# A change to a kernel

A Trainium2 kernel in Tile. Each change is traced through the code before it is run; then its result is given, and at the end why.

## The inputs

From the reference program:

~~~python
kernel_name = 'mk_sandwich_d1_jaxref_r4_050e3d'
_drawn_inputs = setup_inputs
def setup_inputs(seed: int=0):
    np.random.seed(seed)
    _w = jnp.asarray
    def _L0_attn_setup():
        import jax, jax.numpy as jnp
        import numpy as np
        H = 1024
        D = H // 4
        key = jax.random.key(seed)
        k1, k2, k3, k4, k5 = jax.random.split(key, 5)
        x = jax.random.normal(k1, (4, 1024, H), dtype=jnp.float32)
        s_in = 1.0 / np.sqrt(H)
        Wqkv = jax.random.normal(k2, (H, 3 * D), dtype=jnp.float32) * s_in
        bqkv = jax.random.normal(k3, (3 * D,), dtype=jnp.float32) * 0.01
        Wo = jax.random.normal(k4, (D, H), dtype=jnp.float32) * (1.0 / np.sqrt(D))
        bo = jax.random.normal(k5, (H,), dtype=jnp.float32) * 0.01
        return {'x': x, 'Wqkv': Wqkv, 'bqkv': bqkv, 'Wo': Wo, 'bo': bo}
    _L0_attn_in = _L0_attn_setup()
    def _L0_ffn_setup():
        import jax, jax.numpy as jnp
        import numpy as np
        D = 1024
        F = 2752
        B, S = (4, 512)
        key = jax.random.key(seed)
        k_x, k_g, k_u, k_d = jax.random.split(key, 4)
        scale = 0.02
        return {'x': jax.random.normal(k_x, (B, S, D), dtype=jnp.float32), 'W_gate': jax.random.normal(k_g, (F, D), dtype=jnp.float32) * scale, 'W_up': jax.random.normal(k_u, (F, D), dtype=jnp.float32) * scale, 'W_down': jax.random.normal(k_d, (D, F), dtype=jnp.float32) * scale}
    _L0_ffn_in = _L0_ffn_setup()
    _d = {'L0_attn_x': _L0_attn_in['x'], 'L0_attn_Wqkv': _L0_attn_in['Wqkv'], 'L0_attn_bqkv': _L0_attn_in['bqkv'], 'L0_attn_Wo': _L0_attn_in['Wo'], 'L0_attn_bo': _L0_attn_in['bo'], 'L0_ffn_W_gate': _L0_ffn_in['W_gate'], 'L0_ffn_W_up': _L0_ffn_in['W_up'], 'L0_ffn_W_down': _L0_ffn_in['W_down']}
    _x0 = _d['L0_attn_x']
    _d['L0_attn_x'] = jax.random.normal(jax.random.fold_in(jax.random.key(seed), 1), (1, 2048, 1024), dtype=_x0.dtype)
    del _x0
    return _d
def setup_inputs(seed=0):
    import zlib
    import numpy as np
    out = dict(_drawn_inputs(seed))
    spreads = {}
    factors = {}
    for name, (base, spread) in spreads.items():
        noise = np.random.default_rng([zlib.crc32(name.encode()), seed]).standard_normal(out[name].shape)
        drawn = base * np.exp(spread * noise) if base else spread * noise
        out[name] = jnp.asarray(drawn.astype(out[name].dtype))
    for name, factor in factors.items():
        out[name] = (out[name] * factor).astype(out[name].dtype)
    return out
~~~

## The kernel

This version passes the check below.

~~~python
from contextlib import ExitStack
import concourse.bass as bass
import concourse.tile as tile
from concourse import mybir
from concourse.masks import make_identity
from concourse._compat import with_exitstack
F32 = mybir.dt.float32
F32R = mybir.dt.float32r
AF = mybir.ActivationFunctionType
ALU = mybir.AluOpType
AX = mybir.AxisListType
PSUM = bass.MemoryType.PSUM
P = 128
T = 2048
C = 1024
D = 256
F = 2752
NT = T // P
NC_ = C // P
G = 512
NG = T // G
TB = G // P
FB = F // P
FR = F - FB * P
NKB = T // P
EPS = 1e-5
NPAIR = 10
HS = ("A11", "A12", "A22", "S1", "S2", "S3", "S4")
@with_exitstack
def block_kernel(ctx, tc, x, wqk, wv, bqk, bv, wo, bo, wgu, wlast, wd, out):
    nc = tc.nc
    def pool(name, side=None, **kw):
        return tc.alloc_tile_pool(name=name, bufs=1, side=side, reuse_waits="tile", **kw)
    def tl(p, shape, dt, name):
        return p.tile(shape, dt, tag=name, name=name, bufs=1)
    cpool = pool("const")
    ident = tl(cpool, [P, P], F32, "ident")
    make_identity(nc, ident)
    bqk_s = tl(cpool, [P, 4], F32, "bqk_s")
    bv_s = tl(cpool, [P, D], F32, "bv_s")
    bo_s = tl(cpool, [P, C], F32, "bo_s")
    mhalf = tl(cpool, [P, 16], F32, "mhalf")[:, 0:1]
    nc.vector.memset(mhalf, -0.5)
    ys = [tl(cpool, [P, 32], F32, f"ys{i}") for i in range(2 * TB)]
    NSM = 8
    small = [tl(cpool, [P, 32], F32, f"small{i}") for i in range(NSM)]
    small_n = [0]
    def small_tile():
        small_n[0] += 1
        return small[small_n[0] % NSM]
    bank_pool = pool("banks", space=PSUM)
    bank = [tl(bank_pool, [P, 512], F32, f"bank{i}") for i in range(8)]
    dram = ctx.enter_context(tc.tile_pool(name="dram", bufs=1, space=bass.MemoryType.DRAM))
    q_d = [tl(dram, [P, 2, G], F32, f"q_d{g}") for g in range(NG)]
    xT_d = [tl(dram, [C, G], F32, f"xT_d{g}") for g in range(NG)]
    at_d = [tl(dram, [P, C], F32, f"at_d{t}") for t in range(NT)]
    x1_d = [tl(dram, [P, C], F32, f"x1_d{t}") for t in range(NT)]
    hd = [[{n: tl(dram, [P, 512], F32, f"hd{s}_{p}_{n}") for n in HS} for p in range(NPAIR)] for s in range(2)]
    xs_d = [[tl(dram, [P, C], F32, f"xs_d{c}_{k}") for k in range(2)] for c in range(NC_ // 2)]
    td = [{n: tl(dram, [P, 512], F32, f"td{p}_{n}") for n in ("T1", "T2", "T3", "T4")} for p in range(NPAIR)]
    hr_d = [[tl(dram, [P, 512], F32, f"hr_d{s}_{k}") for k in range(2)] for s in range(2)]
    hl_d = [[tl(dram, [FR, 512], F32, f"hl_d{s}_{k}") for k in range(2)] for s in range(2)]
    a1 = tl(cpool, [P, 8, 2, 512], F32R, "a1")
    a2 = tl(cpool, [P, 8, 2, 512], F32R, "a2")
    f4 = [tl(cpool, [P, C], F32, f"f4_{i}") for i in range(5)]
    f2p = [tl(cpool, [P, C], F32, f"f2p{i}") for i in range(2)]
    f2 = [f2p[i // 2][:, (i % 2) * 512 : (i % 2) * 512 + 512] for i in range(4)] + [tl(cpool, [P, 512], F32, "f2_4")]
    rpool = pool("right", side="right")
    kx = tl(rpool, [P, 8, 2, 512], F32R, "kx")
    wvo = tl(rpool, [P, 4, 2, 512], F32R, "wvo")
    qa = tl(rpool, [P, 2, 2, 512], F32R, "qa")
    def slot(t, i):
        return t[:, i, :, :]
    def f32(ap):
        return ap.bitcast(F32)
    def split(hi, lo, src, lo_engine=None):
        nc.scalar.copy(hi, src)
        (lo_engine or nc.vector).tensor_tensor(lo, src, f32(hi), ALU.subtract)
    def norm_stats(halves, pin=None):
        s = small_tile()
        for i, h in enumerate(halves):
            b = nc.vector.bn_stats(s[:, 6 * i : 6 * i + 6], h)
            if pin:
                pin(b)
        nc.vector.bn_aggr(s[:, 12:14], s[:, 0:12])
        nc.vector.tensor_scalar(s[:, 14:15], s[:, 13:14], EPS, None, ALU.add)
        nc.gpsimd.tensor_tensor(s[:, 15:16], s[:, 14:15], mhalf, ALU.pow)
        return s[:, 12:13], s[:, 15:16], s
    def norm_rows(t, scalar):
        m, r, s = norm_stats([t[:, 0:512], t[:, 512:1024]])
        if scalar:
            nc.gpsimd.tensor_scalar(s[:, 16:17], m, r, -1.0, ALU.mult, ALU.mult)
            nc.scalar.activation(t, t, AF.Identity, bias=s[:, 16:17], scale=r)
        else:
            nc.vector.tensor_scalar(t, t, m, r, ALU.subtract, ALU.mult)
    def transpose_rows(t, dst, tb, banks):
        for hf in range(2):
            b = banks[hf]
            for j in range(4):
                cb = 4 * hf + j
                nc.tensor.transpose(b[:, j * P : (j + 1) * P], t[:, cb * P : (cb + 1) * P], ident)
            src = b.rearrange("p (j t) -> p j t", j=4)
            cols = slice(tb * P, (tb + 1) * P)
            split(dst[:, 4 * hf : 4 * hf + 4, 0, cols], dst[:, 4 * hf : 4 * hf + 4, 1, cols], src)
    def mm3(o, w, m, first, last):
        nc.tensor.matmul(o, w[0], m[0], start=first, stop=False)
        nc.tensor.matmul(o, w[0], m[1], start=False, stop=False)
        nc.tensor.matmul(o, w[1], m[0], start=False, stop=last)
    def kT(d, g):
        return slot(kx, 4 * d + g)
    vt = a1.rearrange("p a b c -> p (a b c)").rearrange("p (k h d) -> p k h d", h=2, d=D)
    xin, wraw, qst = f4[0:4], [f4[4], f2p[1]], f2[0:2]
    vst = [f2[4][:, 0:D], f2[4][:, D:]]
    wv_s = wvo.rearrange("p a b c -> p (a b c)").rearrange("p (k h d) -> p k h d", h=2, d=D)
    wqk_pool = pool("wqk", side="right")
    wqk_s = [tl(wqk_pool, [P, 8, 2, P], F32R, f"wqk{i}") for i in range(4)]
    x0_pool = pool("x0")
    xT = [tl(x0_pool, [P, 8, 2, G], F32R, "xT0"), a2]
    def load_x(t):
        nc.sync.dma_start(xin[t % TB], x[t * P : (t + 1) * P, :])
    raw_n = [0]
    WARM = 28
    def load_wqk(i):
        r = wraw[raw_n[0] % 2].rearrange("p (c f) -> p c f", f=P)
        raw_n[0] += 1
        nc.scalar.dma_start(r, wqk[i])
        split(wqk_s[i][:, :, 0, :], wqk_s[i][:, :, 1, :], r)
    def load_wv(i):
        r = wraw[raw_n[0] % 2].rearrange("p (c f) -> p c f", f=D)
        raw_n[0] += 1
        nc.scalar.dma_start(r, wv[:, 4 * i : 4 * i + 4, :])
        split(wv_s[:, 4 * i : 4 * i + 4, 0, :], wv_s[:, 4 * i : 4 * i + 4, 1, :], r)
    def prep1(t, banks):
        r = xin[t % TB]
        norm_rows(r, False)
        transpose_rows(r, xT[(t // TB) % 2], t % TB, banks)
        if t + TB < NT:
            load_x(t + TB)
    def qk(g, i, b):
        xg = xT[g % 2]
        for c in range(8):
            mm3(b, (wqk_s[i][:, c, 0, :], wqk_s[i][:, c, 1, :]), (xg[:, c, 0, :], xg[:, c, 1, :]), c == 0, c == 7)
        if i < 2 or g == 0:
            dst = kT(i, g) if i < 2 else qa[:, i - 2, :, :]
            nc.scalar.activation(dst[:, 0, :], b, AF.Identity, bias=bqk_s[:, i : i + 1])
            nc.vector.scalar_tensor_tensor(dst[:, 1, :], b, bqk_s[:, i : i + 1], f32(dst[:, 0, :]), ALU.add, ALU.subtract)
        else:
            s = qst[i % 2]
            nc.scalar.activation(s, b, AF.Identity, bias=bqk_s[:, i : i + 1])
            nc.sync.dma_start(q_d[g][:, i - 2, :], s)
    def v_block(g, tb, b):
        xg = xT[g % 2]
        cols = slice(tb * P, (tb + 1) * P)
        for c in range(8):
            nc.tensor.matmul(b, xg[:, c, 0, cols], wv_s[:, c, :, :].rearrange("p a f -> p (a f)"), start=(c == 0), stop=False)
            nc.tensor.matmul(b[:, D:], xg[:, c, 1, cols], wv_s[:, c, 0, :], start=False, stop=(c == 7))
        k = g * TB + tb
        s = vst[tb % 2]
        nc.vector.tensor_tensor(s, b[:, :D], bv_s, ALU.add)
        nc.vector.tensor_tensor(s, b[:, D:], s, ALU.add)
        split(vt[:, k, 0, :], vt[:, k, 1, :], s)
    for _ in range(WARM):
        nc.tensor.transpose(bank[5][:, 0:P], ident, ident)
    load_x(0)
    load_wv(0)
    load_x(1)
    load_wv(1)
    load_x(2)
    load_x(3)
    nc.scalar.dma_start(bv_s, bv.partition_broadcast(P))
    nc.scalar.dma_start(bqk_s, bqk)
    for tb in range(TB):
        prep1(tb, (bank[2 * (tb % 2)], bank[2 * (tb % 2) + 1]))
        load_wqk(tb)
        v_block(0, tb, bank[6 + tb % 2])
    nc.scalar.dma_start(bo_s, bo.partition_broadcast(P))
    qraw = f4[4].rearrange("p (d q) -> p d q", d=2)
    pair = [(f4[0], f4[1]), (f4[2], f4[3]), (f2p[0], f2p[1])]
    wo_s = wvo.rearrange("p a b c -> p (a b c)").rearrange("p (d h c) -> p d h c", d=2, h=2)
    pT = [a2[:, 4 * i : 4 * i + 4, :, :].rearrange("p a b c -> p (a b c)").rearrange("p (k h q) -> p k h q", h=2, q=P) for i in range(2)]
    o_s = [f2[4][:, 0:D], f2[4][:, D:]]
    EARLY = 2 * TB
    def q_load(g):
        nc.sync.dma_start(qraw, q_d[g])
        split(qs[g % 2][:, :, 0, :], qs[g % 2][:, :, 1, :], qraw)
    def scores(i, j):
        cols = slice((i % TB) * P, (i % TB + 1) * P)
        q = qs[(i // TB) % 2]
        for d in range(2):
            k = kT(d, j)
            mm3(bank[j], (q[:, d, 0, cols], q[:, d, 1, cols]), (k[:, 0, :], k[:, 1, :]), d == 0, d == 1)
        nc.vector.tensor_reduce(ys[i % 4][:, j : j + 1], bank[j], AX.X, ALU.max)
    def softmax(i):
        s = ys[i % 4]
        nc.vector.tensor_reduce(s[:, 4:5], s[:, 0:4], AX.X, ALU.max)
        nc.vector.tensor_scalar(s[:, 5:6], s[:, 4:5], -1.0 / 16.0, None, ALU.mult)
        for j in range(4):
            nc.scalar.activation(p_s[:, j * 512 : j * 512 + 512], bank[j], AF.Exp, bias=s[:, 5:6], scale=1.0 / 16.0, accum_out=s[:, 8 + j : 9 + j])
        nc.vector.tensor_reduce(s[:, 12:13], s[:, 8:12], AX.X, ALU.add)
        nc.vector.reciprocal(s[:, 13:14], s[:, 12:13])
    def turn(i, j):
        b = bank[(4, 7)[j % 2]]
        for n in range(4):
            k = 4 * j + n
            nc.tensor.transpose(b[:, n * P : (n + 1) * P], p_s[:, k * P : (k + 1) * P], ident)
        d = pT[i % 2][:, 4 * j : 4 * j + 4, :, :]
        split(d[:, :, 0, :], d[:, :, 1, :], b.rearrange("p (n q) -> p n q", n=4))
    def attend(i):
        b = bank[6]
        p = pT[i % 2]
        for k in range(NKB):
            nc.tensor.matmul(b, p[:, k, 0, :], vt[:, k, :, :].rearrange("p h d -> p (h d)"), start=(k == 0), stop=False)
            nc.tensor.matmul(b[:, D:], p[:, k, 1, :], vt[:, k, 0, :], start=False, stop=(k == NKB - 1))
        o = o_s[i % 2]
        nc.scalar.copy(o, b[:, :D])
        nc.vector.tensor_tensor(o, b[:, D:], o, ALU.add)
    def turn_o(i):
        b = bank[5][:, 0:D]
        for d in range(2):
            nc.tensor.transpose(b[:, d * P : (d + 1) * P], o_s[i % 2][:, d * P : (d + 1) * P], ident)
        split(oTs[i % 2][:, :, 0, :], oTs[i % 2][:, :, 1, :], b.rearrange("p (d q) -> p d q", d=2))
    def proj(i):
        a = pair[i % 3][0] if i < EARLY else f4[i % 2]
        oT = oTs[i % 2]
        for h, b in ((1, bank[5]), (0, bank[7])):
            cols = slice(h * 512, h * 512 + 512)
            for d in range(2):
                mm3(b, (oT[:, d, 0, :], oT[:, d, 1, :]), (wo_s[:, d, 0, cols], wo_s[:, d, 1, cols]), d == 0, d == 1)
            nc.vector.scalar_tensor_tensor(a[:, cols], b, ys[i % 4][:, 13:14], bo_s[:, cols], ALU.mult, ALU.add)
        if i >= EARLY:
            nc.sync.dma_start(at_d[i], a)
    def residual(t, a, xt):
        m, r, s = norm_stats([a[:, 0:512], a[:, 512:1024]], tc.keep_in_program_order if t >= EARLY else None)
        nc.gpsimd.tensor_scalar(s[:, 16:17], m, r, -1.0, ALU.mult, ALU.mult)
        nc.scalar.activation(a, a, AF.Identity, bias=s[:, 16:17], scale=r)
        (nc.gpsimd if t >= EARLY else nc.vector).tensor_tensor(xt, xt, a, ALU.add)
        nc.sync.dma_start(x1_d[t], xt)
        m, r, s = norm_stats([xt[:, 0:512], xt[:, 512:1024]])
        nc.gpsimd.tensor_scalar(s[:, 16:17], m, r, -1.0, ALU.mult, ALU.mult)
        nc.scalar.activation(a, xt, AF.Identity, bias=s[:, 16:17], scale=r)
    for g in range(NG):
        for i in range(4):
            qk(g, i, bank[4 + i % 2])
            if g + 1 < NG:
                prep1((g + 1) * TB + i, (bank[2 * (i % 2)], bank[2 * (i % 2) + 1]))
        if 0 < g < NG - 1:
            for tb in range(TB):
                v_block(g, tb, bank[6 + tb % 2])
    x0_pool.release()
    wqk_pool.release()
    wpool = pool("w")
    wr = [tl(wpool, [P, C], F32, f"wr{i}") for i in range(2)]
    qb = tl(wpool, [P, 2, 2, 512], F32R, "qb")
    spool = pool("s")
    p_s = tl(spool, [P, T], F32, "p_s")
    oTs = [tl(spool, [P, 2, 2, P], F32R, f"oTs{i}") for i in range(2)]
    xe = tl(spool, [P, C], F32, "xe")
    xpool = pool("xb", side="right")
    xb = tl(xpool, [P, 8, 2, 512], F32R, "xb")
    qs = [qa, qb]
    for j in range(4):
        scores(0, j)
    softmax(0)
    q_load(1)
    for tb in range(TB):
        v_block(NG - 1, tb, bank[6 + tb % 2])
    for d in range(2):
        nc.scalar.dma_start(f4[d], wo[d * P : (d + 1) * P, :])
        split(wo_s[:, d, 0, :], wo_s[:, d, 1, :], f4[d])
    def xpose(t, a, b, banks):
        for hf in range(2):
            o = banks[hf]
            for j in range(4):
                cb = 4 * hf + j
                nc.tensor.transpose(o[:, j * P : (j + 1) * P], a[:, cb * P : (cb + 1) * P], ident)
            s = b[:, hf * 512 : hf * 512 + 512]
            nc.scalar.copy(s, o)
            d = xT_d[t // TB][hf * 512 : hf * 512 + 512, (t % TB) * P : (t % TB + 1) * P]
            nc.sync.dma_start(d.rearrange("(j p) t -> p j t", p=P), s.rearrange("p (j t) -> p j t", j=4))
    def two(t):
        return t.rearrange("p (j n) -> p j n", j=2)
    def by_half(t):
        return t.rearrange("p (j c) h n -> p j c h n", j=2)
    def load_xq(r, g, cb):
        nc.sync.dma_start(two(r), xT_d[g].rearrange("(j c p) t -> c p j t", j=2, p=P)[cb])
    def split_xq(dst, cb, r):
        d = by_half(dst)
        split(d[:, :, cb, 0, :], d[:, :, cb, 1, :], two(r))
    q2 = [qa, qb]
    XQ = {"B11": (xb, 0), "B21": (xb, 4), "T1": (kx, 0), "T3": (kx, 4), "T4": (a1, 0), "B22": (a1, 4)}
    def xq(name, cb):
        if name == "T2":
            return q2[cb // 2][:, cb % 2, :, :]
        t, c = XQ[name]
        return t[:, c + cb, :, :]
    def split_x(name, cb, src):
        d = xq(name, cb)
        split(d[:, 0, :], d[:, 1, :], src)
    L, R = slice(0, 512), slice(512, 1024)
    def sum_x(r1, r2):
        add = lambda o, a, b, op: nc.vector.tensor_tensor(o, a, b, op)
        add(r2[:, R], r2[:, R], r2[:, L], ALU.subtract)
        add(r2[:, L], r2[:, L], r1[:, L], ALU.subtract)
        add(r1[:, L], r2[:, R], r1[:, L], ALU.add)
        add(r1[:, R], r1[:, R], r1[:, L], ALU.subtract)
    def build_x(g, cb, r1, r2):
        load_xq(r1, g, cb)
        load_xq(r2, g + 1, cb)
        split_xq(xb, cb, r1)
        split_x("B22", cb, r2[:, R])
        sum_x(r1, r2)
        split_x("T2", cb, r1[:, L])
        split_xq(kx, cb, r2)
        split_x("T4", cb, r1[:, R])
    pin = tc.keep_in_program_order
    def split_later(dst, src):
        pin(nc.scalar.copy(dst[:, :, 0, :], src))
        pin(nc.vector.tensor_tensor(dst[:, :, 1, :], src, f32(dst[:, :, 0, :]), ALU.subtract))
    def first_load(cb, r1, r2):
        load_xq(r1, 0, cb)
        load_xq(r2, 1, cb)
    def first_sums(cb, r1, r2):
        split_later(by_half(xb)[:, :, cb], two(r1))
        sum_x(r1, r2)
        nc.sync.dma_start(xs_d[cb][0], r1)
        nc.sync.dma_start(xs_d[cb][1], r2)
    class First:
        def __init__(self, dst, halves):
            self.dst, self.halves = dst, halves
        def load(self, r):
            self.r = r
            for h, d in zip((L, R), self.halves):
                nc.sync.dma_start(r[:, h], d)
        def use(self):
            split_later(self.dst, two(self.r))
    t13 = [First(by_half(kx)[:, :, cb], (xs_d[cb][1][:, L], xs_d[cb][1][:, R])) for cb in range(4)]
    t2 = [First(q2[n], (xs_d[2 * n][0][:, L], xs_d[2 * n + 1][0][:, L])) for n in range(2)]
    t4 = [First(by_half(a1)[:, :, cb], (xs_d[cb][0][:, R], xT_d[1][(4 + cb) * P : (5 + cb) * P, :])) for cb in range(4)]
    class Ring:
        def __init__(self, tiles):
            self.idle = list(tiles)
        def get(self):
            return self.idle.pop(0)
        def free(self, t):
            self.idle.append(t)
    flat = lambda t: t.rearrange("p a b c -> p (a b c)")
    slots = Ring([])
    raws = Ring([f4[4], f2p[0], f2p[1], wr[0]])
    raws2 = Ring([])
    class Feeder:
        def __init__(self):
            self.loads, self.preps = [], []
        def pump(self):
            went = True
            while went:
                went = False
                if self.loads and self.loads[0][0]():
                    self.loads.pop(0)[1]()
                    went = True
                if self.preps and self.preps[0][0]():
                    self.preps.pop(0)[1]()
                    went = True
    feed = Feeder()
    class Slot:
        t = None
        def need(self):
            assert self.t is not None
            return self.t
        def done(self):
            slots.free(self.t)
            self.t = None
            feed.pump()
    def w4(t):
        return t.rearrange("p (c h f) -> p c h f", h=2, f=P)
    def d4(t):
        return t.rearrange("p (x h n) -> p x h n", x=2, h=2)
    class Pair:
        def __init__(self, *src):
            self.src = src
            self.s = {}
            one, two_, three, four = Slot(), Slot(), Slot(), Slot()
            self.slot = [one, two_, three, four]
            self.at = {"A11": (one, 0), "A12": (one, 4), "S2": (two_, 0), "S1": (two_, 4), "S3": (three, 0), "S4": (three, 4), "A22": (four, 0)}
        def queue_load(self):
            feed.loads.append((lambda: len(raws.idle) >= 2, self.load))
        def load(self):
            self.r = [raws.get(), raws.get()]
            for r, w in zip(self.r, self.src):
                nc.sync.dma_start(r.rearrange("p (c f) -> p c f", f=P), w)
            self.loaded = True
        loaded = False
        def put(self, slot, src, c0=0):
            if c0 == 0:
                slot.t = slots.get()
            n = src.shape[1] // P
            d = w4(slot.t)[:, c0 : c0 + n]
            split(d[:, :, 0, :], d[:, :, 1, :], src.rearrange("p (c f) -> p c f", f=P))
        def prep(self, i):
            g1, g2 = self.r
            if i == 0:
                self.put(self.slot[0], g1)
            elif i == 1:
                s2 = f2[4]
                nc.vector.tensor_tensor(g1[:, L], g1[:, L], g2[:, L], ALU.subtract)
                nc.vector.tensor_tensor(g2[:, L], g2[:, L], g2[:, R], ALU.add)
                nc.vector.tensor_tensor(s2, g2[:, R], g1[:, L], ALU.subtract)
                nc.vector.tensor_tensor(g1[:, R], g1[:, R], s2, ALU.subtract)
                self.put(self.slot[1], s2)
                self.put(self.slot[1], g2[:, L], 4)
            elif i == 2:
                self.put(self.slot[2], g1)
                raws.free(g1)
            else:
                self.put(self.slot[3], g2[:, R])
                raws.free(g2)
        def queue_prep(self, i):
            feed.preps.append((lambda: self.loaded and len(slots.idle) > 0, lambda: self.prep(i)))
    class Single(Pair):
        def __init__(self, src):
            self.src = src
            self.one = Slot()
            self.at = {"A11": (self.one, 0), "A12": (self.one, 4)}
        def queue_load(self):
            feed.loads.append((lambda: len(raws.idle) >= 1, self.load))
        def load(self):
            self.r = raws.get()
            nc.sync.dma_start(self.r.rearrange("p (c f) -> p c f", f=P), self.src)
            self.loaded = True
        def prep(self, i):
            self.put(self.one, self.r)
            raws.free(self.r)
    class Step:
        def __init__(self, t, s, half=False):
            self.src, self.half = (t, s), half
            self.slot = Slot()
        loaded = False
        def queue(self):
            feed.loads.append((lambda: len(raws.idle) >= 1, self.load))
            feed.preps.append((lambda: self.loaded and len(slots.idle) > 0, self.prep))
        def load(self):
            self.r = r = raws.get()
            t, s = self.src
            if self.half:
                nc.sync.dma_start(r[0:FR, L], t)
                nc.sync.dma_start(r[0:FR, R], s)
                nc.sync.dma_start(r[FR : 2 * FR, R], s)
            else:
                nc.sync.dma_start(r[:, L], t)
                nc.sync.dma_start(r[:, R], s)
            self.loaded = True
        def prep(self):
            self.slot.t = slots.get()
            v, r = d4(self.slot.t), self.r
            if self.half:
                nc.gpsimd.memset(f32(v[FR : 2 * FR, 1, 1, :]), 0.0)
                nc.scalar.copy(v[:, 1, 0, :], r[:, R])
                nc.vector.tensor_tensor(v[0:FR, 1, 1, :], r[0:FR, R], f32(v[0:FR, 1, 0, :]), ALU.subtract)
                split(v[0:FR, 0, 0, :], v[FR : 2 * FR, 0, 0, :], r[0:FR, L])
            else:
                split(v[:, :, 0, :], v[:, :, 1, :], two(r))
            raws.free(r)
    def mmc(o, w, m, first, last, chained, pin=lambda m: m):
        for n, (i, j) in enumerate(((0, 0), (0, 1), (1, 0))):
            one = nc.tensor.matmul(o, w[i], m[j], start=first and n == 0, stop=last and n == 2, skip_group_check=chained)
            if n == 0:
                pin(one)
    def prod(o, w, a, b, first=True):
        slot, c0 = w.at[a]
        v = w4(slot.need())
        for cb in range(4):
            x = xq(b, cb)
            mmc(o, (v[:, c0 + cb, 0, :], v[:, c0 + cb, 1, :]), (x[:, 0, :], x[:, 1, :]), first and cb == 0, cb == 3, not first)
    def add(o, a, b, op=ALU.add):
        nc.vector.tensor_tensor(o, a, b, op)
    def silu(o, a):
        nc.scalar.activation(o, a, AF.Silu)
    def gate_up(s, p, wg, wu, bg, jobs):
        ag, au, cg, cu = bg
        g11, g12, g22, g21, u11, u12, u22 = tmp[0:7]
        job = list(jobs)
        def background():
            if job:
                job.pop(0)()
        def put(name, t):
            nc.sync.dma_start(hd[s][p][name], t)
        prod(ag, wg, "A11", "B11")
        nc.scalar.copy(g11, ag)
        prod(au, wu, "A11", "B11")
        nc.scalar.copy(u11, au)
        background()
        prod(cg, wg, "A12", "B21")
        wg.slot[0].done()
        add(g11, cg, g11)
        silu(g11, g11)
        prod(cu, wu, "A12", "B21")
        wu.slot[0].done()
        add(u11, cu, u11)
        add(g11, g11, u11, ALU.mult)
        put("A11", g11)
        background()
        prod(ag, wg, "S2", "T2", False)
        nc.scalar.copy(g12, ag)
        prod(au, wu, "S2", "T2", False)
        nc.scalar.copy(u12, au)
        prod(cg, wg, "S1", "T1")
        wg.slot[1].done()
        prod(cu, wu, "S1", "T1")
        wu.slot[1].done()
        background()
        prod(ag, wg, "S3", "T3", False)
        nc.scalar.copy(g22, ag)
        add(g22, cg, g22)
        silu(g22, g22)
        prod(au, wu, "S3", "T3", False)
        nc.scalar.copy(u22, au)
        add(u22, cu, u22)
        add(g22, g22, u22, ALU.mult)
        put("A22", g22)
        background()
        prod(ag, wg, "A22", "T4", False)
        wg.slot[3].done()
        silu(g21, ag)
        prod(au, wu, "A22", "T4", False)
        wu.slot[3].done()
        add(g21, au, g21, ALU.mult)
        put("A12", g21)
        prod(cg, wg, "S4", "B22", False)
        wg.slot[2].done()
        add(g12, cg, g12)
        silu(g12, g12)
        prod(cu, wu, "S4", "B22", False)
        wu.slot[2].done()
        add(u12, cu, u12)
        add(g12, g12, u12, ALU.mult)
        add(u22, g12, g22)
        add(u12, g11, g12, ALU.subtract)
        add(u11, u22, g11, ALU.subtract)
        add(g12, g21, u11, ALU.subtract)
        put("S1", u22)
        put("S3", u12)
        put("S2", u11)
        put("S4", g12)
    def gate_up_rest(s, wp, wu, bg):
        ap, au, cp, cu = bg
        g11, g12, g22, g21, u11, u12, u22 = tmp[0:7]
        prod(ap, wp, "A11", "B11")
        nc.scalar.copy(g11, ap)
        prod(au, wu, "A11", "B11")
        nc.scalar.copy(u12, au)
        prod(cp, wp, "A12", "B21")
        wp.slot[0].done()
        add(g11, cp, g11)
        silu(g11, g11)
        prod(cu, wu, "A11", "T1")
        prod(ap, wp, "S2", "T2", False)
        nc.scalar.copy(g12, ap)
        prod(au, wu, "A12", "B21", False)
        add(g11, au, g11, ALU.mult)
        nc.sync.dma_start(hr_d[s][0], g11)
        prod(cp, wp, "S1", "T1")
        wp.slot[1].done()
        prod(cu, wu, "A12", "B22", False)
        wu.one.done()
        add(u12, cu, u12)
        prod(ap, wp, "S3", "T3", False)
        nc.scalar.copy(g22, ap)
        add(u22[:FR, :], cp[FR : 2 * FR, :], g22[FR : 2 * FR, :])
        add(g22[:FR, :], cp[:FR, :], g22[:FR, :])
        silu(g22[:FR, :], g22[:FR, :])
        add(g22[:FR, :], g22[:FR, :], u22[:FR, :], ALU.mult)
        nc.sync.dma_start(hl_d[s][1], g22[:FR, :])
        prod(ap, wp, "A22", "T4", False)
        wp.slot[3].done()
        silu(g21[:FR, :], ap[:FR, :])
        add(g21[:FR, :], ap[FR : 2 * FR, :], g21[:FR, :], ALU.mult)
        nc.sync.dma_start(hl_d[s][0], g21[:FR, :])
        prod(cp, wp, "S4", "B22", False)
        wp.slot[2].done()
        add(g12, cp, g12)
        silu(g12, g12)
        add(g12, g12, u12, ALU.mult)
        nc.sync.dma_start(hr_d[s][1], g12)
    def load_down(p):
        for r, fb in zip(f4[0:2], (p, p + NPAIR)):
            nc.sync.dma_start(r, wd[fb * P : (fb + 1) * P, :])
    def down_weights(p):
        r1, r2 = f4[0:2]
        pin(nc.vector.tensor_tensor(r2[:, R], r2[:, R], r1[:, R], ALU.subtract))
        add(r1[:, R], r1[:, R], r1[:, L], ALU.subtract)
        add(r1[:, L], r2[:, R], r1[:, L])
        add(r2[:, L], r2[:, L], r1[:, L], ALU.subtract)
        for n, t in (("T1", r1[:, R]), ("T3", r2[:, R]), ("T2", r1[:, L]), ("T4", r2[:, L])):
            nc.sync.dma_start(td[p][n], t)
    def wd_half(fb, j):
        return wd[fb * P : fb * P + (P if fb < FB else FR), j * 512 : j * 512 + 512]
    class Down:
        def __init__(self, s):
            def steps(a, t):
                return [Step(t(p), hd[s][p][a]) for p in range(NPAIR)]
            def rest(k, j):
                return [Step(wd_half(2 * NPAIR, j), hr_d[s][k]), Step(wd_half(FB, j), hl_d[s][k], True)]
            p3 = steps("S4", lambda p: wd_half(p + NPAIR, 1))
            self.groups = [
                ("a", True, steps("A11", lambda p: wd_half(p, 0))),
                ("c", True, steps("A12", lambda p: wd_half(p + NPAIR, 0)) + rest(0, 0)),
                ("a", False, steps("S2", lambda p: td[p]["T2"])),
                ("c", True, steps("S1", lambda p: td[p]["T1"])),
                ("a", False, steps("S3", lambda p: td[p]["T3"])),
                ("a", False, steps("A22", lambda p: td[p]["T4"]) + rest(1, 0)),
                ("c", False, p3[:2]),
                ("a", True, rest(1, 1)),
                ("c", False, p3[2:] + rest(0, 1)),
            ]
        def queue(self):
            for _, _, steps in self.groups:
                for st_ in steps:
                    st_.queue()
    def mm_step(o, step, t, first, last, chained, pin=lambda m: m):
        v = d4(step.slot.need())
        cols = slice(t * P, (t + 1) * P)
        if step.half:
            pin(nc.tensor.matmul(o, v[:, 1, 0, cols], v[:, 0, 0, :], start=first, stop=False, skip_group_check=chained))
            nc.tensor.matmul(o, v[:, 1, 1, cols], v[:, 0, 0, :], start=False, stop=last, skip_group_check=chained)
        else:
            mmc(o, (v[:, 1, 0, cols], v[:, 1, 1, cols]), (v[:, 0, 0, :], v[:, 0, 1, :]), first, last, chained, pin)
    LATE = 5
    def run_steps(banks, steps, first, out, job=None, late=0):
        n = len(steps) - late
        for i in range(n):
            for t in range(TB):
                mm_step(banks[t], steps[i], t, first and i == 0, i == len(steps) - 1, not first)
                if i == len(steps) - 1:
                    out(t)
            steps[i].slot.done()
            if job and i % 3 == 2:
                job()
        for t in range(TB) if late else ():
            for i in range(n, len(steps)):
                mm_step(banks[t], steps[i], t, False, i == len(steps) - 1, not first, tc.keep_in_program_order)
            out(t)
        for i in range(n, len(steps)):
            steps[i].slot.done()
    def finish(t, s, yt, spare=None):
        xt_ = raws2.get() if spare is None else spare
        if spare is None:
            nc.sync.dma_start(xt_, x1_d[t])
        nc.vector.bn_aggr(s[:, 12:14], s[:, 0:12])
        nc.vector.tensor_scalar(s[:, 14:15], s[:, 13:14], EPS, None, ALU.add)
        nc.gpsimd.tensor_tensor(s[:, 15:16], s[:, 14:15], mhalf, ALU.pow)
        nc.vector.tensor_scalar(s[:, 16:17], s[:, 12:13], -1.0, None, ALU.mult)
        nc.scalar.activation(yt[:, R], yt[:, R], AF.Identity, bias=s[:, 16:17])
        nc.vector.tensor_scalar(yt[:, L], yt[:, L], s[:, 12:13], None, ALU.subtract)
        for i, h in enumerate((L, R)):
            nc.vector.scalar_tensor_tensor(xt_[:, h], yt[:, h], s[:, 15:16], xt_[:, h], ALU.mult, ALU.add)
            (nc.sync if spare is None or i == 0 else nc.scalar).dma_start(out[t * P : (t + 1) * P, h], xt_[:, h])
        if spare is None:
            raws2.free(xt_)
    def run_down(s, dn, A, B, x1, jobs):
        job = list(jobs)
        def background():
            if job:
                job.pop(0)()
        def stats(k, h):
            nc.vector.bn_stats(ys[k][:, 6 * h : 6 * h + 6], y[k][:, (L, R)[h]])
        def copy(k, h, b):
            nc.scalar.copy(y[k][:, (L, R)[h]], b)
        def onto(k, h, b):
            add(y[k][:, (L, R)[h]], b, y[k][:, (L, R)[h]])
        def after_p1(t):
            copy(t, 0, A[t])
        def after_p2(t):
            onto(t, 0, B[t])
            stats(t, 0)
        def after_p6(t):
            copy(t, 1, A[t])
        def after_p7(t):
            copy(TB + t, 1, A[t])
            onto(TB + t, 1, B[t])
        def after_p4(t):
            copy(TB + t, 0, A[t])
            stats(TB + t, 0)
        def after_rest(t):
            onto(TB + t, 1, A[t])
            stats(TB + t, 1)
            finish((2 * s + 1) * TB + t, ys[TB + t], y[TB + t], x1[TB + t])
        def after_p3(t):
            onto(t, 1, B[t])
            stats(t, 1)
            finish(2 * s * TB + t, ys[t], y[t], x1[t])
        outs = [after_p1, after_p2, after_p6, lambda t: None, after_p7, after_p4, lambda t: None, after_rest, after_p3]
        for i, ((which, first, steps), o) in enumerate(zip(dn.groups, outs)):
            run_steps(A if which == "a" else B, steps, first, o, background, LATE if i == len(outs) - 1 else 0)
        for j in job:
            j()
    X, Y = bank[0:4], bank[4:8]
    half = []
    for s in range(2):
        pairs = [tuple(Pair(wgu[p, m], wgu[p + NPAIR, m]) for m in range(2)) for p in range(NPAIR)]
        rest = Pair(wgu[2 * NPAIR, 0], wlast), Single(wgu[2 * NPAIR, 1])
        dn = Down(s)
        half.append((pairs, rest, dn))
        for wg, wu in pairs:
            wg.queue_load()
            wu.queue_load()
            for i in range(4):
                wg.queue_prep(i)
                wu.queue_prep(i)
        for w in rest:
            w.queue_load()
        wp, wu = rest
        wp.queue_prep(0)
        wu.queue_prep(0)
        for i in range(1, 4):
            wp.queue_prep(i)
        dn.queue()
    room = [(f4[2], f4[3]), (wr[1], xe)]
    for i in range(NT):
        more = i + 1 < NT
        if i % TB == 0 and TB <= i < NT - TB:
            q_load(i // TB + 1)
        turn(i, 0)
        turn(i, 1)
        if more:
            scores(i + 1, 0)
            scores(i + 1, 1)
        turn(i, 2)
        turn(i, 3)
        if more:
            scores(i + 1, 2)
            scores(i + 1, 3)
            softmax(i + 1)
        if i < EARLY:
            nc.sync.dma_start(pair[i % 3][1], x[i * P : (i + 1) * P, :])
        if i > 0:
            turn_o(i - 1)
        if i == NT - 1:
            for f in order[:4]:
                f.use()
        attend(i)
        if i > 0:
            proj(i - 1)
        if 2 <= i < EARLY + 2:
            xpose(i - 2, *pair[(i - 2) % 3], (bank[6], bank[5]))
        if 0 < i <= EARLY:
            residual(i - 1, *pair[(i - 1) % 3])
        cb = i - EARLY - 3
        if 0 <= cb < 4:
            first_sums(cb, *room[cb % 2])
        if 0 <= cb + 1 < 4:
            first_load(cb + 1, *room[(cb + 1) % 2])
        if i == NT - 4:
            feed.pump()
        if i == NT - 2:
            for n in range(2):
                slots.free(flat(a2[:, 2 * n : 2 * n + 2, :, :]))
            feed.pump()
            order = [t2[0], t13[0], t13[1], t13[2], t2[1], t13[3]] + t4
            spare = f4[2], f4[3], wr[1], xe
            for f, r in zip(order, spare):
                f.load(r)
    turn_o(NT - 1)
    proj(NT - 1)
    last = f4[2], f4[3], wr[1], bo_s
    for n in range(4, 8):
        order[n].load(last[n % 4])
    spool.release()
    xipool = pool("xi")
    xi = [tl(xipool, [P, C], F32, f"xi{i}") for i in range(4)]
    y = f4[0:4] + xi
    tmp = [xi[i // 2][:, (i % 2) * 512 : (i % 2) * 512 + 512] for i in range(8)]
    for n in range(2, 4):
        slots.free(flat(a2[:, 2 * n : 2 * n + 2, :, :]))
    for n in range(2):
        slots.free(flat(wvo[:, 2 * n : 2 * n + 2, :, :]))
    feed.pump()
    def late(p):
        return EARLY + p if 0 <= p < NT - EARLY else None
    def first(p):
        if p == 0:
            for n in range(4, 6):
                order[n].use()
                order[n + 4].load(last[n % 4])
    def ahead(p):
        if p == 0:
            for n in range(6, 10):
                order[n].use()
            raws2.free(wr[1])
            raws2.free(bo_s)
        if late(p - 1):
            xpose(late(p - 1), *f4[2:4], Y[0:2])
        if late(p):
            nc.sync.dma_start(f4[2], at_d[late(p)])
            nc.sync.dma_start(f4[3], x[late(p) * P : (late(p) + 1) * P, :])
        down_weights(p)
    def behind(p):
        if p + 1 < NPAIR:
            load_down(p + 1)
        if late(p):
            residual(late(p), *f4[2:4])
    load_down(0)
    for s in range(2):
        pairs, rest, dn = half[s]
        bg, other = (X, Y) if s == 0 else (Y, X)
        for p in range(NPAIR):
            jobs = [] if s else [lambda: first(p), lambda: ahead(p), lambda: behind(p)]
            gate_up(s, p, *pairs[p], bg, jobs)
        gate_up_rest(s, *rest, bg)
        def next_x(cb):
            r1, r2 = raws2.get(), raws2.get()
            build_x(2, cb, r1, r2)
            raws2.free(r1)
            raws2.free(r2)
        if s == 0:
            run_down(s, dn, other, bg, 2 * TB * [None], [lambda cb=cb: next_x(cb) for cb in range(4)])
        else:
            xpool.release()
            x1pool = pool("x1", side="right")
            x1 = [tl(x1pool, [P, C], F32, f"x1_{k}") for k in range(2 * TB)]
            run_down(s, dn, other, bg, x1, [lambda k=k: nc.sync.dma_start(x1[k], x1_d[2 * TB + k]) for k in range(2 * TB)])
    xipool.release()
    wpool.release()
    x1pool.release()
    rpool.release()
    bank_pool.release()
    cpool.release()
def kernel(L0_attn_x, L0_attn_Wqkv, L0_attn_bqkv, L0_attn_Wo, L0_attn_bo, L0_ffn_W_gate, L0_ffn_W_up, L0_ffn_W_down):
    import numpy as np
    import concourse.bacc as bacc
    from concourse.bass_utils import run_bass_kernel_spmd
    def blocks(w):
        return w.reshape(NC_, P, -1, P).transpose(2, 1, 0, 3)
    x, w, b = np.asarray(L0_attn_x), np.asarray(L0_attn_Wqkv), np.asarray(L0_attn_bqkv)
    wgt, wut = np.asarray(L0_ffn_W_gate).T, np.asarray(L0_ffn_W_up).T
    arrays = {
        "x": x.reshape(T, C),
        "wqk": blocks(np.concatenate([w[:, D : 2 * D], w[:, :D]], axis=1)),
        "wv": w[:, 2 * D :].reshape(NC_, P, D).transpose(1, 0, 2),
        "bqk": np.concatenate([b[D : 2 * D], b[:D]]).reshape(4, P).T,
        "bv": b[2 * D :],
        "wo": np.asarray(L0_attn_Wo),
        "bo": np.asarray(L0_attn_bo),
        "wgu": np.stack([blocks(wgt[:, : FB * P]), blocks(wut[:, : FB * P])], axis=1),
        "wlast": blocks(np.concatenate([wgt[:, FB * P :], wut[:, FB * P :]], axis=1))[0],
        "wd": np.asarray(L0_ffn_W_down).T,
    }
    arrays = {n: np.ascontiguousarray(a) for n, a in arrays.items()}
    nc = bacc.Bacc("TRN2", target_bir_lowering=False, num_devices=1, dynamic_dma_scratch_size=2048)
    args = [nc.dram_tensor(n, a.shape, mybir.dt.from_np(a.dtype), kind="ExternalInput").ap() for n, a in arrays.items()]
    out = nc.dram_tensor("out", (T, C), F32, kind="ExternalOutput").ap()
    with tile.TileContext(nc, schedule_with_timeline_sim=True) as tc:
        block_kernel(tc, *args, out)
    r = run_bass_kernel_spmd(nc, [arrays], core_ids=[0])
    return r.results[0]["out"].reshape(x.shape)
~~~

## The check

Each version is built for the chip and then run in the instruction-level simulator with its race detector on. The run must end, and the outputs must be finite and agree with the reference within bounds. A version can fail by a data race, a semaphore race, a deadlock, NaN or inf, wrong values, a read of memory that it has not written, or a refusal by the build. The simulator fills memory that was never written with NaN and refuses most reads of bytes that still belong to an earlier tile. Tile gives a tile its slot at its first write; tiles of one tag take their slots in the order in which the code first writes them, while other ready work may be reordered; a deadlock over slots is found when the kernel is built. The race detector takes semaphore waits and drains, with what follows from them, as order. Queue order serves between TensorE's matmuls and transposes, except in the row-tile case below; on another engine it does not order a compute instruction's write after an earlier compute instruction's read, whatever the distance. It also counts as data races, when nothing orders them, two engines on one PSUM bank and 32-partition quadrant, reads included; two matmuls from different row tiles of one tiling mode into one bank and quadrant; and two Pool instructions in which different Q7 cores both read or both write the same 16 partitions, the cores being counted from each operand's start partition. A wait on an engine's compute instruction covers its earlier compute instructions. Most reads of SBUF or PSUM bytes last written under another tensor's name are refused, padding included.

## Change 1, to the kernel above

~~~diff
--- before.py
+++ after.py
@@ -82,12 +82,16 @@
             b = nc.vector.bn_stats(s[:, 6 * i : 6 * i + 6], h)
             if pin:
                 pin(b)
-        nc.vector.bn_aggr(s[:, 12:14], s[:, 0:12])
-        nc.vector.tensor_scalar(s[:, 14:15], s[:, 13:14], EPS, None, ALU.add)
+        b = nc.vector.bn_aggr(s[:, 12:14], s[:, 0:12])
+        if pin:
+            pin(b)
+        b = nc.vector.tensor_scalar(s[:, 14:15], s[:, 13:14], EPS, None, ALU.add)
+        if pin:
+            pin(b)
         nc.gpsimd.tensor_tensor(s[:, 15:16], s[:, 14:15], mhalf, ALU.pow)
         return s[:, 12:13], s[:, 15:16], s
-    def norm_rows(t, scalar):
-        m, r, s = norm_stats([t[:, 0:512], t[:, 512:1024]])
+    def norm_rows(t, scalar, pin=None):
+        m, r, s = norm_stats([t[:, 0:512], t[:, 512:1024]], pin)
         if scalar:
             nc.gpsimd.tensor_scalar(s[:, 16:17], m, r, -1.0, ALU.mult, ALU.mult)
             nc.scalar.activation(t, t, AF.Identity, bias=s[:, 16:17], scale=r)
@@ -124,15 +128,11 @@
         r = wraw[raw_n[0] % 2].rearrange("p (c f) -> p c f", f=P)
         raw_n[0] += 1
         nc.scalar.dma_start(r, wqk[i])
-        split(wqk_s[i][:, :, 0, :], wqk_s[i][:, :, 1, :], r)
-    def load_wv(i):
-        r = wraw[raw_n[0] % 2].rearrange("p (c f) -> p c f", f=D)
-        raw_n[0] += 1
-        nc.scalar.dma_start(r, wv[:, 4 * i : 4 * i + 4, :])
-        split(wv_s[:, 4 * i : 4 * i + 4, 0, :], wv_s[:, 4 * i : 4 * i + 4, 1, :], r)
+        tc.keep_in_program_order(nc.scalar.copy(wqk_s[i][:, :, 0, :], r))
+        tc.keep_in_program_order(nc.vector.tensor_tensor(wqk_s[i][:, :, 1, :], r, f32(wqk_s[i][:, :, 0, :]), ALU.subtract))
     def prep1(t, banks):
         r = xin[t % TB]
-        norm_rows(r, False)
+        norm_rows(r, False, tc.keep_in_program_order)
         transpose_rows(r, xT[(t // TB) % 2], t % TB, banks)
         if t + TB < NT:
             load_x(t + TB)
@@ -148,31 +148,109 @@
             s = qst[i % 2]
             nc.scalar.activation(s, b, AF.Identity, bias=bqk_s[:, i : i + 1])
             nc.sync.dma_start(q_d[g][:, i - 2, :], s)
-    def v_block(g, tb, b):
+    def v_products(g, tb, b, c0, c1, run, pin=lambda i: i):
         xg = xT[g % 2]
         cols = slice(tb * P, (tb + 1) * P)
-        for c in range(8):
-            nc.tensor.matmul(b, xg[:, c, 0, cols], wv_s[:, c, :, :].rearrange("p a f -> p (a f)"), start=(c == 0), stop=False)
-            nc.tensor.matmul(b[:, D:], xg[:, c, 1, cols], wv_s[:, c, 0, :], start=False, stop=(c == 7))
+        for h, c in [(h, c) for r in range(c0, c1, run) for h in range(2) for c in range(r, r + run)]:
+            if h == 0:
+                pin(nc.tensor.matmul(b, xg[:, c, 0, cols], wv_s[:, c, :, :].rearrange("p a f -> p (a f)"), start=(c == 0), stop=False))
+            else:
+                pin(nc.tensor.matmul(b[:, D:], xg[:, c, 1, cols], wv_s[:, c, 0, :], start=False, stop=(c == 7)))
+    def v_out(g, tb, b, pin=lambda i: i):
         k = g * TB + tb
         s = vst[tb % 2]
-        nc.vector.tensor_tensor(s, b[:, :D], bv_s, ALU.add)
-        nc.vector.tensor_tensor(s, b[:, D:], s, ALU.add)
-        split(vt[:, k, 0, :], vt[:, k, 1, :], s)
-    for _ in range(WARM):
-        nc.tensor.transpose(bank[5][:, 0:P], ident, ident)
-    load_x(0)
-    load_wv(0)
+        pin(nc.vector.tensor_tensor(s, b[:, :D], bv_s, ALU.add))
+        pin(nc.vector.tensor_tensor(s, b[:, D:], s, ALU.add))
+        pin(nc.scalar.copy(vt[:, k, 0, :], s))
+        pin(nc.vector.tensor_tensor(vt[:, k, 1, :], s, f32(vt[:, k, 0, :]), ALU.subtract))
+    def v_block(g, tb, b):
+        v_products(g, tb, b, 0, 8, 1)
+        v_out(g, tb, b)
+    pin = tc.keep_in_program_order
+    L, R = slice(0, 512), slice(512, 1024)
+    nc.sync.dma_start(xin[0][:, L], x[0:P, L])
+    nc.scalar.dma_start(xin[0][:, R], x[0:P, R])
     load_x(1)
-    load_wv(1)
+    for i, r in enumerate(wraw):
+        nc.scalar.dma_start(r.rearrange("p (c f) -> p c f", f=D), wv[:, 4 * i : 4 * i + 4, :])
     load_x(2)
     load_x(3)
     nc.scalar.dma_start(bv_s, bv.partition_broadcast(P))
     nc.scalar.dma_start(bqk_s, bqk)
-    for tb in range(TB):
-        prep1(tb, (bank[2 * (tb % 2)], bank[2 * (tb % 2) + 1]))
-        load_wqk(tb)
-        v_block(0, tb, bank[6 + tb % 2])
+    nc.scalar.copy(ys[0][:, 0:1], mhalf)
+    warm = qa[:, 0, 0, 0:P]
+    nc.scalar.copy(warm, ident)
+    for _ in range(WARM):
+        nc.tensor.matmul(bank[5][:, 0:P], warm, warm, start=True, stop=True)
+    def hi(dst, src):
+        pin(nc.scalar.copy(dst, src))
+    def lo(dst, src, h):
+        pin(nc.vector.tensor_tensor(dst, src, f32(h), ALU.subtract))
+    def split_wv(i):
+        r = wraw[i].rearrange("p (c f) -> p c f", f=D)
+        w = wv_s[:, 4 * i : 4 * i + 4]
+        hi(w[:, :, 0, :], r)
+        lo(w[:, :, 1, :], r, w[:, :, 0, :])
+    def turned(tb, h):
+        b = bank[2 * (tb % 2) + h].rearrange("p (j t) -> p j t", j=4)
+        d = xT[0][:, 4 * h : 4 * h + 4, :, tb * P : (tb + 1) * P]
+        hi(d[:, :, 0, :], b)
+        lo(d[:, :, 1, :], b, d[:, :, 0, :])
+    def turn_x(tb):
+        for h in range(2):
+            for j in range(4):
+                cb = 4 * h + j
+                pin(nc.tensor.transpose(bank[2 * (tb % 2) + h][:, j * P : (j + 1) * P], xin[tb][:, cb * P : (cb + 1) * P], ident))
+    def stats(tb):
+        return norm_stats([xin[tb][:, L], xin[tb][:, R]], pin)
+    def normed(tb, h, st):
+        r = xin[tb][:, h]
+        pin(nc.vector.tensor_scalar(r, r, st[0], st[1], ALU.subtract, ALU.mult))
+    def normed_scalar(tb, st):
+        m, r, q = st
+        nc.gpsimd.tensor_scalar(q[:, 16:17], m, r, -1.0, ALU.mult, ALU.mult)
+        pin(nc.scalar.activation(xin[tb], xin[tb], AF.Identity, bias=q[:, 16:17], scale=r))
+    vb = bank[6:8]
+    st = stats(0)
+    normed(0, L, st)
+    normed(0, R, st)
+    turn_x(0)
+    split_wv(0)
+    turned(0, 0)
+    turned(0, 1)
+    v_products(0, 0, vb[0], 0, 4, 4, pin)
+    load_x(TB)
+    st = stats(1)
+    split_wv(1)
+    v_products(0, 0, vb[0], 4, 8, 4, pin)
+    normed(1, slice(0, C), st)
+    turn_x(1)
+    st = stats(2)
+    turned(1, 0)
+    turned(1, 1)
+    v_out(0, 0, vb[0], pin)
+    v_products(0, 1, vb[1], 0, 8, 8, pin)
+    load_x(TB + 1)
+    load_wqk(0)
+    normed_scalar(2, st)
+    turn_x(2)
+    st = stats(3)
+    turned(2, 0)
+    turned(2, 1)
+    v_out(0, 1, vb[1], pin)
+    v_products(0, 2, vb[0], 0, 8, 8, pin)
+    load_x(TB + 2)
+    load_wqk(1)
+    normed_scalar(3, st)
+    turn_x(3)
+    turned(3, 0)
+    turned(3, 1)
+    v_out(0, 2, vb[0], pin)
+    v_products(0, 3, vb[1], 0, 8, 8, pin)
+    load_x(TB + 3)
+    load_wqk(2)
+    v_out(0, 3, vb[1], pin)
+    load_wqk(3)
     nc.scalar.dma_start(bo_s, bo.partition_broadcast(P))
     qraw = f4[4].rearrange("p (d q) -> p d q", d=2)
     pair = [(f4[0], f4[1]), (f4[2], f4[3]), (f2p[0], f2p[1])]
~~~

### Trace

1. Hunks in order.
 - `norm_stats`: `bn_aggr` and the EPS add are now pinned when `pin` is given. `norm_rows` takes `pin`. Same `small` tiles.
 - `load_wqk`: its split is written out as a pinned pair. `load_wv` is gone. `prep1` passes the pin.
 - `v_block` becomes `v_products` (banks 6/7, xT, `wv_s`) plus `v_out` (`vst`, `vt`).
 - Start-up: `xin[0]` is loaded in halves from two queues, and `wraw[0..1]` take wv directly. One column of `ys[0]` and 128 columns of `qa` are written. The 28 warm transposes become F32R matmuls into bank 5.
 - The `for tb` loop is unrolled by hand, with transposes in banks 0-3, `load_x(TB..TB+3)`, and `load_wqk(0..3)`.

2. Names. `pin` and `L, R` are bound before `stats`, `hi`, `lo` and `normed` run, and later rebound to the same values. `split`'s parameters `hi, lo` are local to it, so the new functions do not disturb it. `run_down` defines its own `stats`. Is `load_wv` called anywhere else? Its two calls were both in the removed block. `raw_n` now starts at 0 instead of 2 when `load_wqk(0)` runs; 2 % 2 is 0, so the same `wraw[0]` is chosen.

3. Warm-up operands. `warm = qa[:, 0, 0, 0:P]` is F32R, and `nc.scalar.copy(warm, ident)` writes all 128 columns before the matmuls read them. Stationary [128,128], moving [128,128], output `bank[5][:, 0:P]` in F32, 512 bytes in one bank: legal, both operands in SBUF. Does the identity leak into a result? Bank 5 is next written by `qk(0, 1, bank[5])`, whose c == 0 matmul has `start=True` over all 512 columns. `qa` is overwritten whole by `qk(0, 2)` and `qk(0, 3)` through `dst[:, 0, :]` and `dst[:, 1, :]`, before `scores(0, j)`. These are tracked accesses to one tile, so the writes wait for the warm reads.

4. `nc.scalar.copy(ys[0][:, 0:1], mhalf)`: `mhalf` comes from the vector memset. `scores(0, 0)` writes that column by `tensor_reduce` before `softmax(0)` reads `s[:, 0:4]`. No stale value survives.

5. Loads. Does `xin[0]` get every byte? Columns 0-511 come from sync and 512-1023 from scalar. `stats(0)` reads both halves, and each read depends on its own DMA. `wraw[i]` viewed as `p (c f)` with f = 256 gives c = 4, matching `wv[:, 4*i : 4*i+4, :]`. `split_wv(i)` fills `wv_s[:, 4i:4i+4]`, both h parts. Together i = 0, 1 cover all 8 chunks.

6. `v_products` by hand.
 - Arguments (0, 4, 4): r = 0; h = 0 with c 0..3, then h = 1 with c 0..3. Only h = 0, c = 0 has `start=True`.
 - Arguments (4, 8, 4): h = 0 with c 4..7, then h = 1 with c 4..7; `stop` falls on the last.
 - Arguments (0, 8, 8): eight full-width, then eight on `b[:, D:]`, one start, last stop.
 - Arguments (0, 8, 1), from `v_block`: exactly the old alternation.

 Could a `start` clear another group's bits? The Trainium skill's page on PSUM says the clear covers the whole 2 KiB bank on the quadrants written. Between the two halves for tb = 0, nothing else goes to bank 6; the warm matmuls go to bank 5 and transposes to 0-3. The `b[:, D:]` products follow a full-width write of their columns, so they add. Each of the 24 partial products occurs once.

7. First reads of xT and wv. The first half needs chunks 0..3 of xT (`turned(0, 0)`) and of `wv_s` (`split_wv(0)`), both written earlier. The second half needs chunks 4..7: `turned(0, 1)` and `split_wv(1)` stand before it. For tb = 1, 2, 3, `turned(tb, 0)` and `turned(tb, 1)` precede `v_products(0, tb, ...)`.

8. PSUM sharing. Transposes: tb 0 to banks 0/1, tb 1 to 2/3, tb 2 to 0/1, tb 3 to 2/3. `turn_x(2)` follows `turned(0, *)`, and `turn_x(3)` follows `turned(1, *)`. Can ScalarE and VectorE read one bank together? In `turned`, `lo` reads `f32(d[:, :, 0, :])`, which `hi` writes, so it waits; the next `hi` reads the other bank. For values, bank 6 is drained by `v_out(0, 0)` before `v_products(0, 2)`, and bank 7 by `v_out(0, 1)` before `v_products(0, 3)`. `qk(0, ...)` uses banks 4 and 5. Tracked accesses to one bank by different engines carry waits.

9. Statistics. `stats(0..3)` take `small[1..4]`. `st` is rebound only after use: `normed(1, slice(0, C), st)` precedes `st = stats(2)`, and `normed_scalar(2, st)` precedes `st = stats(3)`. `normed_scalar` forms -m*r in column 16 and applies x*r - m*r, equal to (x - m)*r apart from rounding. Its bias and scale are [P, 1] SBUF columns. The Pool multiply reads `r`, which Pool's `pow` wrote on the same partitions with the same start, so each core reads its own, and Tile tracks the dependency too.

10. In-place overwrites. Is `normed(0, L, st)` ordered after the `bn_stats` reads on VectorE, where queue order does not count? It consumes `s[:, 15:16]` from Pool, and that waited for the EPS add, a VectorE instruction after both `bn_stats`; that wait covers them. For `normed_scalar` the same chain reaches ScalarE.

11. Refills. `load_x(TB)` overwrites `xin[0]` after `turn_x(0)`; `load_x(TB+1)` follows `turn_x(1)`, and so on. The main loop's `prep1(4 + i)` then finds tokens 4..7 in `xin[0..3]`. `load_wqk(0)` overwrites `wraw[0]` after `split_wv(0)`; `load_wqk(2)` comes after the splits of `load_wqk(0)`. All four `wqk_s` are complete before `qk(0, 0)`. `vst[tb % 2]` is rewritten only after the earlier `v_out` in program order, and the tile tracking gives the waits.

12. Could pinning close a cycle? Every data edge and every pinned edge points forward in the written order: for example `split_wv(0)` stands after its DMA, and `v_out(0, 2)` after `v_products(0, 2)`. ScalarE-issued DMAs such as `load_wqk(2)` wait only on earlier work. All tiles have their own tag with one buffer and no successor before the releases, so no slot wait is added. Pinning a `transpose`, `activation` or `tensor_scalar` needs those calls to return an instruction. The printed code already pins `matmul`, `copy`, `tensor_tensor` and `bn_stats` returns; the builder's code for the others is left out.

13. Weighing. No fault is found in data flow, banks, accumulation or order. The riskiest new access is the split accumulation in bank 6, closed by `start=(c == 0)` appearing once, with only pinned products to that bank between. Next is `qa` as warm operand, closed by the full rewrite in `qk(0, 2)` and `qk(0, 3)`. The version is expected to pass; the residual risk is a builder rule about pinning or the F32R warm matmul.

Verdict before the run: it passes the check (chance of passing: 88 in 100).

### Result

The version passed the check.

## Why change 1 passed

A near version read memory that it had not written, or went out of bounds:

~~~text
RuntimeError: Attempt to read data for sbuf tensor wvo_347 (id: 38) accessed memory that's uninitialized
~~~

From that version to this one:

~~~diff
--- before.py
+++ after.py
@@ -129,5 +129,6 @@
         raw_n[0] += 1
         nc.scalar.dma_start(r, wqk[i])
-        split(wqk_s[i][:, :, 0, :], wqk_s[i][:, :, 1, :], r)
+        tc.keep_in_program_order(nc.scalar.copy(wqk_s[i][:, :, 0, :], r))
+        tc.keep_in_program_order(nc.vector.tensor_tensor(wqk_s[i][:, :, 1, :], r, f32(wqk_s[i][:, :, 0, :]), ALU.subtract))
     def prep1(t, banks):
         r = xin[t % TB]
@@ -148,8 +149,8 @@
             nc.scalar.activation(s, b, AF.Identity, bias=bqk_s[:, i : i + 1])
             nc.sync.dma_start(q_d[g][:, i - 2, :], s)
-    def v_products(g, tb, b, run, pin=lambda i: i):
+    def v_products(g, tb, b, c0, c1, run, pin=lambda i: i):
         xg = xT[g % 2]
         cols = slice(tb * P, (tb + 1) * P)
-        for h, c in [(h, c) for r in range(0, 8, run) for h in range(2) for c in range(r, r + run)]:
+        for h, c in [(h, c) for r in range(c0, c1, run) for h in range(2) for c in range(r, r + run)]:
             if h == 0:
                 pin(nc.tensor.matmul(b, xg[:, c, 0, cols], wv_s[:, c, :, :].rearrange("p a f -> p (a f)"), start=(c == 0), stop=False))
@@ -164,5 +165,5 @@
         pin(nc.vector.tensor_tensor(vt[:, k, 1, :], s, f32(vt[:, k, 0, :]), ALU.subtract))
     def v_block(g, tb, b):
-        v_products(g, tb, b, 1)
+        v_products(g, tb, b, 0, 8, 1)
         v_out(g, tb, b)
     pin = tc.keep_in_program_order
@@ -218,8 +219,9 @@
     turned(0, 0)
     turned(0, 1)
-    v_products(0, 0, vb[0], 4, pin)
+    v_products(0, 0, vb[0], 0, 4, 4, pin)
+    load_x(TB)
     st = stats(1)
     split_wv(1)
-    load_x(TB)
+    v_products(0, 0, vb[0], 4, 8, 4, pin)
     normed(1, slice(0, C), st)
     turn_x(1)
@@ -228,5 +230,5 @@
     turned(1, 1)
     v_out(0, 0, vb[0], pin)
-    v_products(0, 1, vb[1], 8, pin)
+    v_products(0, 1, vb[1], 0, 8, 8, pin)
     load_x(TB + 1)
     load_wqk(0)
@@ -237,5 +239,5 @@
     turned(2, 1)
     v_out(0, 1, vb[1], pin)
-    v_products(0, 2, vb[0], 8, pin)
+    v_products(0, 2, vb[0], 0, 8, 8, pin)
     load_x(TB + 2)
     load_wqk(1)
@@ -245,5 +247,5 @@
     turned(3, 1)
     v_out(0, 2, vb[0], pin)
-    v_products(0, 3, vb[1], 8, pin)
+    v_products(0, 3, vb[1], 0, 8, 8, pin)
     load_x(TB + 3)
     load_wqk(2)
~~~

The easiest break is a read of `wv_s` ahead of its write. `split_wv(0)` fills chunks 0..3 of `wv_s` and `split_wv(1)` chunks 4..7. The first call is now `v_products(0, 0, vb[0], 0, 4, 4, pin)`, so it reads only 0..3. The call with 4, 8 stands after `split_wv(1)`, in the same bank, and `start=(c == 0)` fires once, so the group goes on accumulating across the gap.

The near version wrote `v_products(0, 0, vb[0], 4, pin)` there. Its loop `for r in range(0, 8, run)` with run 4 visits r = 0 and r = 4, so it also read chunks 4..7 while `split_wv(1)` came later in the code. Tile had no earlier write for that read to wait for. The message names `wvo`, the tile that `wv_s` views; it does not print the bytes, so chunks 4..7 are the likely ones. The rule comes from the check and the message: bytes that a matmul takes as an operand must be written before they are read.

The rest holds by the code: the warm matmuls read columns of `qa` that `nc.scalar.copy(warm, ident)` wrote, and each xT chunk is turned before its product.

The trace in hindsight. The forecast was right. Step 7 decided it: it places `split_wv(0)` before chunks 0..3 are read and `split_wv(1)` before chunks 4..7, which is what the near version lacked. Step 13 ranked the split accumulation in bank 6 as riskiest rather than this read, but step 6 closed it soundly: 16 matmuls, 24 partial products, one start. Step 12 left open whether `transpose`, `activation` and `tensor_scalar` return something that can be pinned, since the builder's code is left out; the build and pass settle that, and also the F32R warm matmul in this simulator. A run on the chip: not run.

To carry over. When a helper that loops over all chunks is called between the calls that fill those chunks, run its loop by hand and match each chunk read to a write earlier in the code, since Tile can only order a read after a write already issued.
